# A change to a kernel

A Trainium2 kernel in Tile. Each change is traced through the code before it is run; then its result is given, and at the end why.

## The inputs

From the reference program:

~~~python
kernel_name = 'mk_macaron_d1_jaxref_r8_2745a8'
_drawn_inputs = setup_inputs
def setup_inputs(seed: int=0):
    np.random.seed(seed)
    _w = jnp.asarray
    def _L0_attn_setup():
        import jax, jax.numpy as jnp
        import numpy as np
        import math
        HIDDEN = 256
        NUM_HEADS = 16
        HEAD_SIZE = HIDDEN // NUM_HEADS
        BATCH = 2
        SEQ = 256
        key = jax.random.key(seed)
        k_x, k_wq, k_bq, k_wo, k_bo = jax.random.split(key, 5)
        scale_in = 1.0 / math.sqrt(HIDDEN)
        return {'x': jax.random.normal(k_x, (BATCH, SEQ, HIDDEN), dtype=jnp.float32), 'Wqkv': jax.random.normal(k_wq, (HIDDEN, 3 * HIDDEN), dtype=jnp.float32) * scale_in, 'bqkv': jax.random.normal(k_bq, (3 * HIDDEN,), dtype=jnp.float32) * 0.01, 'Wo': jax.random.normal(k_wo, (HIDDEN, HIDDEN), dtype=jnp.float32) * scale_in, 'bo': jax.random.normal(k_bo, (HIDDEN,), dtype=jnp.float32) * 0.01}
    _L0_attn_in = _L0_attn_setup()
    def _L0_ffn_setup():
        import jax, jax.numpy as jnp
        import numpy as np
        HIDDEN = 256
        N_EXPERTS = 8
        N_SHARED = 2
        TOP_K = 2
        MOE_FF = 176
        SHARED_FF = N_SHARED * MOE_FF
        SCALE = 2.5
        BATCH, SEQ = (2, 128)
        key = jax.random.key(seed)
        ks = jax.random.split(key, 8)
        s = 0.02
        return {'hidden_states': jax.random.normal(ks[0], (BATCH, SEQ, HIDDEN), jnp.float32), 'gate_w': jax.random.normal(ks[1], (N_EXPERTS, HIDDEN), jnp.float32) * s, 'shared_wg': jax.random.normal(ks[2], (SHARED_FF, HIDDEN), jnp.float32) * s, 'shared_wu': jax.random.normal(ks[3], (SHARED_FF, HIDDEN), jnp.float32) * s, 'shared_wd': jax.random.normal(ks[4], (HIDDEN, SHARED_FF), jnp.float32) * s, 'exp_wg': jax.random.normal(ks[5], (N_EXPERTS, MOE_FF, HIDDEN), jnp.float32) * s, 'exp_wu': jax.random.normal(ks[6], (N_EXPERTS, MOE_FF, HIDDEN), jnp.float32) * s, 'exp_wd': jax.random.normal(ks[7], (N_EXPERTS, HIDDEN, MOE_FF), jnp.float32) * s}
    _L0_ffn_in = _L0_ffn_setup()
    _d = {'L0_attn_x': _L0_attn_in['x'], 'L0_attn_Wqkv': _L0_attn_in['Wqkv'], 'L0_attn_bqkv': _L0_attn_in['bqkv'], 'L0_attn_Wo': _L0_attn_in['Wo'], 'L0_attn_bo': _L0_attn_in['bo'], 'L0_ffn_gate_w': _L0_ffn_in['gate_w'], 'L0_ffn_shared_wg': _L0_ffn_in['shared_wg'], 'L0_ffn_shared_wu': _L0_ffn_in['shared_wu'], 'L0_ffn_shared_wd': _L0_ffn_in['shared_wd'], 'L0_ffn_exp_wg': _L0_ffn_in['exp_wg'], 'L0_ffn_exp_wu': _L0_ffn_in['exp_wu'], 'L0_ffn_exp_wd': _L0_ffn_in['exp_wd']}
    _x0 = _d['L0_attn_x']
    _d['L0_attn_x'] = jax.random.normal(jax.random.fold_in(jax.random.key(seed), 1), (4, 512, 256), dtype=_x0.dtype)
    del _x0
    return _d
def setup_inputs(seed=0):
    import zlib
    import numpy as np
    out = dict(_drawn_inputs(seed))
    spreads = {}
    factors = {'L0_attn_bqkv': 4.878,
     'L0_attn_bo': 5.872,
     'L0_ffn_gate_w': 8.569,
     'L0_ffn_shared_wg': 2.893,
     'L0_ffn_shared_wu': 2.862,
     'L0_ffn_shared_wd': 2.857,
     'L0_ffn_exp_wg': 2.721,
     'L0_ffn_exp_wu': 2.692,
     'L0_ffn_exp_wd': 2.679}
    for name, (base, spread) in spreads.items():
        noise = np.random.default_rng([zlib.crc32(name.encode()), seed]).standard_normal(out[name].shape)
        drawn = base * np.exp(spread * noise) if base else spread * noise
        out[name] = jnp.asarray(drawn.astype(out[name].dtype))
    for name, factor in factors.items():
        out[name] = (out[name] * factor).astype(out[name].dtype)
    return out
~~~

## The kernel

This version passes the check below. Parts that the changes do not touch are left out, as marked.

~~~python
from contextlib import ExitStack
import concourse.bass as bass
import concourse.tile as tile
from concourse import mybir
from concourse.masks import make_causal_mask, make_identity, make_lower_triangular
from concourse._compat import with_exitstack
F32 = mybir.dt.float32
I32 = mybir.dt.int32
U32 = mybir.dt.uint32
PE = mybir.EngineType.PE
SP = mybir.EngineType.SP
AF = mybir.ActivationFunctionType
ALU = mybir.AluOpType
AX = mybir.AxisListType
PSUM = bass.MemoryType.PSUM
DRAM = bass.MemoryType.DRAM
P = 128
B = 4
S = 512
D = 256
NT = S // P
KD = D // P
# ... lines 23 to 25 left out
NH = 2
E = 8
FE = 176
FS = 352
NC = 3
G2 = 2 * FE
FH = FE // 2
T = B * S
# ... lines 34 to 40 stand in the diff
DROP = -1e30
BIG = 3e38
def rows_of(c):
    return min(P, FS - c * P)
@with_exitstack
def macaron(ctx: ExitStack, tc: tile.TileContext, x_in, wqkv_in, bqkv_in, wo_in, bo_in, gate_in,
            swg_in, swu_in, swd_in, egu_in, ewd_in, out):
    nc = tc.nc
    const = ctx.enter_context(tc.tile_pool(name="const", bufs=1))
    work = ctx.enter_context(tc.tile_pool(name="work", bufs=2))
    dram = ctx.enter_context(tc.tile_pool(name="dram", bufs=1, space=DRAM))
    ps = ctx.enter_context(tc.tile_pool(name="ps", bufs=2, space=PSUM))
    ctx.enter_context(tc.manual_schedule())
    def pair_of_banks(name):
        return ps.tile([P, 2, S], F32, tag="pair", name=name)
    def bank(name, tag="single"):
        return ps.tile([P, S], F32, tag=tag, name=name)
    def dense(name):
        return bank(name, "dense")
    xs = [const.tile([P, NT, D], F32, name=f"x{b}") for b in range(B)]
    def load_x(b, eng):
        eng.dma_start(out=xs[b], in_=x_in[b].rearrange("(n p) d -> p n d", p=P))
    gw = const.tile([P, KD, E], F32, name="gw")
    wsg = const.tile([P, KD, FS], F32, name="wsg")
    wsu = const.tile([P, KD, FS], F32, name="wsu")
    wsd = const.tile([P, NC, D], F32, name="wsd")
    wgu = const.tile([P, KD, E * G2], F32, name="wgu")
    wd = const.tile([FH, 2, E * D], F32, name="wd")
    wqkv = const.tile([P, KD, 3 * D], F32, name="wqkv")
    wo = const.tile([P, KD, D], F32, name="wo")
    bv = const.tile([P, D], F32, name="bv")
    bo = const.tile([P, D], F32, name="bo")
    bqk = const.tile([P, 2, NH], F32, name="bqk")
# ... lines 74 to 82 left out
    for lo in (0, E * G2 // 2):
        hi = lo + E * G2 // 2
        nc.sync.dma_start(out=wgu[:, :, lo:hi], in_=egu_in[:, lo:hi].rearrange("(k p) f -> p k f", p=P))
# ... lines 86 to 88 left out
    nc.sync.dma_start(out=bv, in_=bqkv_in[2 * D:3 * D].partition_broadcast(P))
    nc.sync.dma_start(out=bo, in_=bo_in.partition_broadcast(P))
    with nc.allow_non_contiguous_dma(reason="512 biases, once"):
        nc.sync.dma_start(out=bqk, in_=bqkv_in[0:2 * D].rearrange("(s h p) -> p s h", s=2, h=NH))
    ident = const.tile([P, P], F32, name="ident")
    make_identity(nc, ident)
    power = const.tile([P, NT], F32, name="power")
    nc.vector.memset(power, -0.5)
    desc = const.tile([P, NT, E], F32, name="desc")
    for e in range(E):
        nc.vector.memset(desc[:, :, e:e + 1], float(E - e))
    triangle = const.tile([P, S], F32, name="triangle")
    nc.gpsimd.memset(triangle, 0.0)
    make_causal_mask(nc, triangle[:, S - P:S], mask_val=DROP)
    later = const.tile([P, P], F32, name="later")
    make_lower_triangular(nc, later, val=1.0, diag=False)
    ones = const.tile([P, P], F32, name="ones")
    nc.gpsimd.memset(ones, 1.0)
    nfloor = const.tile([P, NT], F32, name="nfloor")
    nc.gpsimd.memset(nfloor, -MASKED)
    nc.gpsimd.affine_select(
        out=nfloor, in_=nfloor, compare_op=ALU.not_equal, fill=BIG,
        base=-(S - 1), pattern=[[P, NT]], channel_multiplier=1,
    )
    def numbers(pool, name, pattern, base=0, channel=0):
        t = pool.tile([P] + [n for _, n in pattern], F32, name=name)
        nc.gpsimd.iota(t, pattern=pattern, base=base, channel_multiplier=channel,
                       allow_small_or_imprecise_dtypes=True)
# ... lines 117 to 124 stand in the diff
    nc.gpsimd.iota(blank[:, D:D + 1], pattern=[[0, 1]], base=T, channel_multiplier=1,
                   allow_small_or_imprecise_dtypes=True)
    nc.gpsimd.memset(blank[:, D + 1:D + 2], -1.0)
    ticked = const.tile([1, 1], F32, name="ticked")
# ... lines 129 to 138 stand in the diff
    extra = const.tile([P, 2], F32, name="extra")
    qscale = const.tile([P, 2], F32, name="qscale")
    qbias = const.tile([P, 2, NH], F32, name="qbias")
    kbias = const.tile([P, 2, NH], F32, name="kbias")
    def blanks():
        nc.gpsimd.memset(va, 0.0)
        nc.gpsimd.memset(va[:, :, :, 0:1], 1.0)
        for v in range(2):
            nc.gpsimd.memset(spread[v], 0.0)
    def constants():
        blocks = ident.rearrange("p (r c) -> p r c", c=32)
        for v in range(2):
            nc.vector.tensor_reduce(own[:, v:v + 1], blocks[:, :, 16 * v:16 * v + 16], AX.XY, ALU.add)
            at0 = 16 * (1 - v)
            nc.vector.tensor_reduce(extra[:, v:v + 1], blocks[:, :, at0:at0 + 1], AX.XY, ALU.add)
        nc.vector.tensor_scalar(qscale, extra, -0.25, 0.25, ALU.mult, ALU.add)
        for v in range(2):
            nc.vector.tensor_scalar(qbias[:, v], bqk[:, 0], qscale[:, v:v + 1], None, ALU.mult)
            nc.vector.tensor_scalar(
                kbias[:, v], bqk[:, 1], own[:, v:v + 1], extra[:, v:v + 1], ALU.mult, ALU.add
            )
    stats, roots, shifts, normed = {}, {}, {}, {}
    def measure(b, tiles=range(NT)):
        if tiles[0] == 0:
            stats[b] = work.tile([P, NT, 2], F32, tag="mv", name="mv", bufs=4)
        for t in tiles:
            st = work.tile([P, 6], F32, tag="st", name="st", bufs=4)
            nc.vector.bn_stats(st, xs[b][:, t, :])
            nc.vector.bn_aggr(stats[b][:, t, :], st)
    def root(b):
        rs = work.tile([P, NT], F32, tag="rs", name="rs", bufs=4)
        nc.gpsimd.tensor_scalar(rs, stats[b][:, :, 1], EPS, None, ALU.add)
        nc.gpsimd.tensor_tensor(rs, rs, power, ALU.pow)
        roots[b] = rs
    def offset(b):
        shift = work.tile([P, NT], F32, tag="nmr", name="nmr", bufs=4)
        nc.vector.scalar_tensor_tensor(shift, stats[b][:, :, 0], -1.0, roots[b], ALU.mult, ALU.mult)
        shifts[b] = shift
    def scale(b, tiles=range(NT), pool=None):
        if tiles[0] == 0:
            normed[b] = (pool or work).tile([P, NT, W], F32, tag="xn", name="xn", bufs=4 if pool else 2)
        for t in tiles:
            nc.scalar.activation(
                normed[b][:, t, 0:D], xs[b][:, t, :], AF.Identity,
                bias=shifts[b][:, t:t + 1], scale=roots[b][:, t:t + 1],
            )
    def transposed(src, k, dst):
        pt = dense("pt")
        for t in range(NT):
# ... lines 188 to 195 stand in the diff
        tc.add_to_no_dep_group(group, ins)
        members.append(ins)
    def tick():
        nc.gpsimd.memset(ticked, 0.0)
    def after(ins, others):
        for o in others:
            tc.add_manual_dep(ins, o.name, SYNC, reason="rows written through indices")
    def small(tag, shape=(P, NT, E)):
        return work.tile(list(shape), F32, tag=tag, name=tag)
    def over(v):
        return v.unsqueeze(2).to_broadcast([P, NT, E])
    def logits(b, half):
        if half == 0:
            tops[b] = {"pl": dense("pl")[:, 0:NT * E].rearrange("p (t e) -> p t e", e=E)}
        pl = tops[b]["pl"]
        for t in (2 * half, 2 * half + 1):
            for k in range(KD):
                nc.tensor.matmul(
                    pl[:, t, :], lhsT=rowsT[b][:, k, t * P:(t + 1) * P], rhs=gw[:, k, :],
                    start=(k == 0), stop=(k == KD - 1),
                )
    def sigmoid(b, i):
        r = tops[b]
        if i == 0:
            r["sc"] = small("r_sc")
            nc.vector.tensor_scalar(r["sc"], r["pl"], -80.0, None, ALU.max)
            nc.scalar.activation(r["sc"], r["sc"], AF.Exp, scale=-1.0)
        else:
            nc.vector.tensor_scalar(r["sc"], r["sc"], 1.0, None, ALU.add)
            nc.vector.reciprocal(r["sc"], r["sc"])
    def top(b, n):
        r = tops[b]
        if n == 0:
            r["best"] = small("r_best", (P, 2, NT))
            r["hot"] = small("r_hot", (P, 2, NT, E))
            src = r["sc"]
        else:
            src = small("r_rest")
            nc.vector.scalar_tensor_tensor(src, r["hot"][:, 0], -4.0, r["sc"], ALU.mult, ALU.add)
        m = r["best"][:, n]
        nc.vector.tensor_reduce(m, src, AX.X, ALU.max)
        eq = small("r_eq")
        nc.vector.tensor_tensor(eq, src, over(m), ALU.is_equal)
        nc.vector.tensor_tensor(eq, eq, desc, ALU.mult)
# ... lines 240 to 264 stand in the diff
        nc.tensor.matmul(pp, lhsT=ones, rhs=cum.rearrange("p t e -> p (t e)"), start=False, stop=True)
        row = small("r_row")
        nc.vector.tensor_tensor(row, pp.rearrange("p (t e) -> p t e", e=E), first_row, ALU.add)
        sel = small("r_sel", (P, 2, NT, E))
        nc.vector.tensor_tensor(sel, r["hot"], row.unsqueeze(1).to_broadcast([P, 2, NT, E]), ALU.mult)
        dest = small("r_dest", (P, 2, NT))
# ... lines 271 to 277 stand in the diff
        rec = small("r_rec", (P, NT))
        nc.vector.reciprocal(rec, den)
        g = work.tile([P, 2, NT], F32, tag="gate", name="gate", bufs=B + 1)
# ... lines 281 to 293 stand in the diff
        return nc.values_load(
# ... lines 295 to 354 stand in the diff
                    nc.tensor.transpose(pt[:, i, k], xb[:, i, k * P:(k + 1) * P], ident)
            xT = fp.tile([P, 2, KD, P], F32, tag="xT", name="xT", bufs=2)
# ... lines 357 to 365 stand in the diff
                to[:, 0:n], second[:, 0:n], float(T), xb[:, 0:n, D], ALU.mult, ALU.add
# ... lines 367 to 376 stand in the diff
                        start=(k == 0), stop=(k == KD - 1),
                    )
            a = fp.tile([P, 2, FE], F32, tag="ab", name="ab", bufs=2)
            nc.scalar.activation(a[:, 0:n], gu[:, 0:n, 0:FE], AF.Silu)
            hb = fp.tile([P, 2, FE], F32, tag="hb", name="hb", bufs=2)
# ... lines 382 to 388 stand in the diff
                    nc.tensor.transpose(pt[:, i, c], hb[:, i, c * FH:(c + 1) * FH], ident)
            hT = fp.tile([FH, 2, 2, P], F32, tag="hT", name="hT", bufs=2)
# ... lines 391 to 400 stand in the diff
                        start=(c == 0), stop=(c == 1),
                    )
            y = fp.tile([P, 2, D], F32, tag="yb", name="yb", bufs=3)
# ... lines 404 to 415 stand in the diff
            if s + AHEAD < N:
                load(s + AHEAD)
# ... lines 418 to 451 stand in the diff
            in_=xs[b][:, 2 * q:2 * q + 2],
        )
    hs, halves, pending, waiting = {}, {}, [], []
    UNITS = NC + 2
    def shared(b, i, silu):
        xnT = rowsT[b]
        if i < NC:
            c, m = i, rows_of(i)
            gs = pair_of_banks("gs")
            for n, w in ((0, wsg), (1, wsu)):
                for k in range(KD):
                    nc.tensor.matmul(
                        gs[:m, n], lhsT=w[:, k, c * P:c * P + m], rhs=xnT[:, k, :],
                        start=(k == 0), stop=(k == KD - 1),
                    )
            def gated():
                h = hs[b, c] = work.tile([P, S], F32, tag="h", name="h", bufs=NC + 1)
# ... lines 469 to 471 left out
                else:
                    nc.scalar.activation(h[:m], gs[:m, 0], AF.Tanh, scale=0.5)
                    nc.vector.scalar_tensor_tensor(h[:m], h[:m], 1.0, gs[:m, 0], ALU.add, ALU.mult)
                nc.vector.tensor_tensor(h[:m], h[:m], gs[:m, 1], ALU.mult)
            return gated
        q = i - NC
        po = dense("po").rearrange("p (i d) -> p i d", d=D)
        for i in range(2):
            t = 2 * q + i
            for c in range(NC):
                m = rows_of(c)
                nc.tensor.matmul(
                    po[:, i, :], lhsT=hs[b, c][:m, t * P:(t + 1) * P], rhs=wsd[:m, c, :],
                    start=(c == 0), stop=(c == NC - 1),
                )
        def added():
            xv = xs[b][:, 2 * q:2 * q + 2, :]
            nc.vector.scalar_tensor_tensor(xv, po, halves[b], xv, ALU.mult, ALU.add)
        return added
    def flush():
        while pending:
            pending.pop(0)()
    def fill(silu=True, lag=1):
        flush()
        pending.append(shared(*waiting.pop(0), silu))
        if not lag:
            flush()
    def wait_with(b):
        waiting.extend((b, i) for i in range(UNITS))
    LEAD = 10
    PER = 2 * NT
    TILES = [0, 3, 2, 1]
    def attention(ap, beside):
        xnTs, qs, ks, mxs, oTs, prs, os = {}, {}, {}, {}, {}, {}, {}
        wes, sums, ats, aTs, avs = {}, {}, {}, {}, {}
        def turn_in(b, k):
            if k == 0:
                xnTs[b] = work.tile([P, KD, S], F32, tag="xnT", name="xnT")
            transposed(normed[b], k, xnTs[b])
        def project(b, half, s):
            xnT = xnTs[b]
            pq = dense("pq")
            for k in range(KD):
                c0 = s * D + half * P
                nc.tensor.matmul(
                    pq, lhsT=wqkv[:, k, c0:c0 + P], rhs=xnT[:, k, :], start=(k == 0), stop=(k == KD - 1)
                )
            name = ("qT", "kT")[s]
            to = ap.tile([P, 2, S], F32, tag=name, name=name, bufs=3)
            for v in range(2):
                if s == 0:
                    nc.vector.tensor_scalar(
                        to[:, v], pq, qscale[:, v:v + 1], qbias[:, v, half:half + 1], ALU.mult, ALU.add
                    )
                else:
                    nc.scalar.activation(
                        to[:, v], pq, AF.Identity, bias=kbias[:, v, half:half + 1], scale=own[:, v:v + 1]
                    )
            (qs, ks)[s][b, half] = to
        def values(b, i):
            xnT = xnTs[b]
# ... lines 533 to 554 left out
        def rows(r):
            return slice(32 * r, 32 * r + 32)
        def max_pair(w, pair):
            b, g, t = w // 16, w // 4 % 4, TILES[w % 4]
            half, v, n = g // 2, g % 2, (t + 1) * P
# ... lines 560 to 587 left out
        def exp_pair(w, pair):
            b, g, c = w // 16, w // 4 % 4, w % 4
            half, v, n = g // 2, g % 2, S - c * P
# ... lines 591 to 605 left out
        def weigh(j, part):
            b, g = j // 4, j % 4
            if part == 0:
                avs[j] = dense("av")
            av = avs[j]
            for c in (2 * part, 2 * part + 1):
                pr = prs.pop(4 * j + c)
                for r in range(4):
                    nc.tensor.matmul(
                        av[rows(r), c * P:S], lhsT=va[:, c, 4 * g + r, :], rhs=pr[:, r],
                        start=(c == 0), stop=(c == NT - 1),
                    )
            if part == 1:
                if g == 0:
                    oTs[b] = ap.tile([P, NG, S], F32, tag="oT", name="oT")
                nc.scalar.copy(oTs[b][:, g, :], av)
# ... lines 622 to 640 left out
                ats[b] = ap.tile([P, NT, D], F32, tag="at", name="at")
# ... lines 642 to 652 left out
        def turn(b, k):
            if k == 0:
                aTs[b] = work.tile([P, KD, S], F32, tag="fT", name="aT")
            transposed(ats[b], k, aTs[b])
        def output(b, i):
            aT = aTs[b]
            py = dense("py").rearrange("p (j d) -> p j d", d=D)
# ... lines 660 to 666 left out
            xv = xs[b][:, 2 * i:2 * i + 2]
            nc.vector.tensor_tensor(xv, xv, py, ALU.add)
        def at_round(s, f, *args):
            beside.setdefault(s, []).append((f, args))
        NW = 16 * B
        for b in range(B):
            r0 = 4 * PER * b
            last = b == B - 1
            if b > 0:
                for s, f, *args in (
# ... lines 677 to 679 left out
                ):
                    at_round(r0 + s, f, b, *args)
            for s, f, *args in (
                (7, behind), (9, bias, 0), (11, bias, 1), (22, masked_weight),
                (24, masked, 0), (26, masked, 1), (28, masked, 2), (30, masked, 3),
            ):
                at_round(r0 + s, f, b, *args)
            if not last:
                for s, f, *args in (
                    (36, normalize, 0), (37, normalize, 1), (38, normalize, 2), (39, normalize, 3),
                    (41, turn, 0), (42, turn, 1), (44, output, 0), (45, output, 1),
                ):
                    at_round(r0 + s, f, b, *args)
        for j in range(4 * B):
            at_round(PER * j + PER - 1 - LEAD, spread_out, j)
            at_round(PER * j - 2, shift, j)
            if j < 4 * B - 1:
                at_round(PER * j + 8, weigh, j, 0)
                at_round(PER * j + 10, weigh, j, 1)
        def run(first, end):
            for s in range(first, end):
# ... lines 701 to 705 left out
                for f, args in beside.get(s, []):
                    f(*args)
        fetch(0, 0)
        fill()
        for t in (0, 1):
            merge(0, 0, t)
            measure(0, (t,))
        for i in range(NT, 2 * NT):
            weighted(0, 0, i)
            joined(0, 0, i)
        fill()
        measure(0, (2, 3))
        root(0)
        fill()
        offset(0)
        scale(0)
        for k in range(KD):
            turn_in(0, k)
        project(0, 0, 0)
        project(0, 0, 1)
        at_round(-9, fill)
        at_round(-7, flush)
        at_round(-7, project, 0, 1, 0)
        at_round(-5, project, 0, 1, 1)
        at_round(-3, values, 0, 0)
        at_round(-1, values, 0, 1)
# ... lines 732 to 753 stand in the diff
        fill()
# ... lines 755 to 763 stand in the diff
        transposed(normed[b], k, rowsT[b])
    def start(fp):
        def turned(b):
            for k in range(KD):
                turn_out(b, k, None if b == B - 1 else fp)
        def scored(b):
            for half in range(2):
                logits(b, half)
        def choose(b):
# ... lines 773 to 785 stand in the diff
        def units(n):
            for _ in range(n):
                fill()
        for b in range(B):
            wait_with(b)
        measure(0)
        root(0)
        measure(1, (0, 1))
        offset(0)
        scale(0, pool=fp)
        measure(1, (2, 3))
        root(1)
        blanks()
        turned(0)
        offset(1)
        scale(1, pool=fp)
# ... lines 802 to 807 stand in the diff
        units(1)
        offset(2)
        scale(2, pool=fp)
# ... lines 811 to 818 stand in the diff
        offset(3)
        scale(3, pool=fp)
        units(1)
        scatter(1)
        scored(2)
        sigmoid(2, 0)
        units(1)
        choose(2)
        units(1)
        turned(3)
        scatter(2)
        scored(3)
        sigmoid(3, 0)
        units(1)
        choose(3)
        units(1)
# ... lines 835 to 846 stand in the diff
    def fetch_kept(b):
# ... lines 848 to 854 stand in the diff
    for b in range(1, B):
        r0 = 8 * NT * b
        at_round(r0 - 41, fetch, 0, b)
        for i in range(2 * NT):
            at_round(r0 - 36 + i, weighted, 0, b, i)
            at_round(r0 - 35 + i, joined, 0, b, i)
        for t in range(NT):
            at_round(r0 - 28 + t, measure, b, (t,))
        at_round(r0 - 24, root, b)
        at_round(r0 - 22, offset, b)
        for i in range(2):
            at_round(r0 - 20 + i, scale, b, (2 * i, 2 * i + 1))
    for b in range(B - 1):
        r0 = 8 * NT * b
        for t in range(NT):
            at_round(r0 + 46 + t, measure, b, (t,))
        at_round(r0 + 50, root, b)
        at_round(r0 + 52, offset, b)
        for i in range(2):
            at_round(r0 + 53 + i, scale, b, (2 * i, 2 * i + 1))
            at_round(r0 + 55 + i, turn_out, b, i)
            at_round(r0 + 59 + i, logits, b, i)
        at_round(r0 + 61, sigmoid, b, 0)
        at_round(r0 + 62, sigmoid, b, 1)
# ... lines 879 to 890 stand in the diff
    at_round(89, keep, 1)
    at_round(104, fetch_kept, 1)
    at_round(117, wait_with, 1)
    for s in (118, 121, 124, 127):
        at_round(s, fill, False)
    at_round(127, wait_with, 2)
    at_round(127, wait_with, 3)
    with tc.tile_pool(name="attention", bufs=1) as ap:
# ... lines 899 to 939 stand in the diff
    from concourse.bass_utils import run_bass_kernel_spmd
    a = {k.split("_", 1)[1]: np.asarray(v) for k, v in inputs.items()}
    heads = np.arange(D).reshape(NH, 4, 2, HD).transpose(0, 2, 1, 3).reshape(D)
    cols = np.concatenate([np.arange(2 * D), 2 * D + heads])
    given = {
        "x": a["attn_x"],
        "wqkv": a["attn_Wqkv"][:, cols],
# ... lines 947 to 949 left out
        "gate": a["ffn_gate_w"].T,
        "swg": a["ffn_shared_wg"].T,
        "swu": a["ffn_shared_wu"].T,
        "swd": a["ffn_shared_wd"].T,
        "egu": np.concatenate([a["ffn_exp_wg"], a["ffn_exp_wu"]], axis=1).reshape(E * G2, D).T,
        "ewd": a["ffn_exp_wd"].transpose(2, 0, 1).reshape(FE, E * D),
    }
    nc = bacc.Bacc("TRN2", target_bir_lowering=False, num_devices=1)
    arrays, args = {}, []
    for name, v in given.items():
        v = np.ascontiguousarray(v)
        arrays[f"in_{name}"] = v
        args.append(nc.dram_tensor(f"in_{name}", v.shape, mybir.dt.from_np(v.dtype), kind="ExternalInput").ap())
    args.append(nc.dram_tensor("out", (B, S, D), F32, kind="ExternalOutput").ap())
    with tile.TileContext(nc) as tc:
        macaron(tc, *args)
    r = run_bass_kernel_spmd(nc, [arrays], core_ids=[0])
    return r.results[0]["out"]
~~~

## The check

Each version is built for the chip and then run in the instruction-level simulator with its race detector on. The run must end, and the outputs must be finite and agree with the reference within bounds. A version can fail by a data race, a semaphore race, a deadlock, NaN or inf, wrong values, a read of memory that it has not written, or a refusal by the build. The simulator fills memory that was never written with NaN and refuses most reads of bytes that still belong to an earlier tile. Tile gives a tile its slot at its first write; tiles of one tag take their slots in the order in which the code first writes them, while other ready work may be reordered; a deadlock over slots is found when the kernel is built.

## Change 1, to the kernel above

~~~diff
--- before.py
+++ after.py
@@ -34,7 +34,10 @@
 W = D + 16
 ROWS = T + P
 PADROW = E * ROWS
-NB = T * 2 // P + E - 1
+GROUPS = [range(B), range(B - 1), range(B - 1, B)]
+FIRST, MOST, LAST = range(3)
+NBS = [len(bs) * S * 2 // P + E - 1 for bs in GROUPS]
+NB = max(NBS)
 EPS = 1e-5
 SCALE = 2.5
 MASKED = -10000.0
@@ -117,8 +120,8 @@
         return t
     token = numbers(const, "token", [[P, B * NT]], channel=1)
     first_row = numbers(const, "first_row", [[0, NT], [ROWS, E]])
-    filled = numbers(const, "filled", [[0, E], [P, T // P]])
-    block = numbers(const, "block", [[1, NB], [0, E]])
+    filled = numbers(const, "filled", [[P, T // P]])
+    block = numbers(const, "block", [[1, NB]])
     block_row = numbers(const, "block_row", [[P, NB]])
     blank = const.tile([P, W], F32, name="blank")
     nc.gpsimd.memset(blank, 0.0)
@@ -129,10 +132,9 @@
     warm = const.tile([P, 1], F32, name="warm")
     nc.scalar.activation(warm, ones[:, 0:1], AF.Exp)
     dispatched, returned = {}, {}
-    for layer in (0, 2):
-        dispatched[layer] = dram.tile([PADROW + P, W], F32, name=f"dispatched{layer}")
-        returned[layer] = dram.tile([2 * T, D], F32, name=f"returned{layer}")
-        nc.sync.dma_start(out=dispatched[layer][PADROW:PADROW + P, :], in_=blank)
+    for g in range(len(GROUPS)):
+        dispatched[g] = dram.tile([PADROW + P, W], F32, name=f"dispatched{g}")
+        returned[g] = dram.tile([2 * T, D], F32, name=f"returned{g}")
     va = const.tile([P, NT, H, 32], F32, name="va")
     spread = [const.tile([P, NT, 4, 32], F32, name=f"spread{v}") for v in range(2)]
     own = const.tile([P, 2], F32, name="own")
@@ -188,8 +190,8 @@
             nc.tensor.transpose(pt[:, t * P:(t + 1) * P], src[:, t, k * P:(k + 1) * P], ident)
         nc.scalar.copy(dst[:, k, :], pt)
     rowsT, counts, gates, tops = {}, {}, {}, {}
-    moves = {0: [], 2: []}
-    backs = {0: [], 2: []}
+    moves = [[] for _ in GROUPS]
+    backs = [[] for _ in GROUPS]
     SYNC = mybir.DependencyInfo(mybir.DependencyClass.Sync, mybir.DependencyReason.DATA)
     def apart(group, members, ins):
         tc.declare_no_dep(ins, group=group, reason="distinct rows")
@@ -240,25 +242,27 @@
         km = r[n] = small(f"r_km{n}", (P, NT))
         nc.vector.tensor_reduce(km, eq, AX.X, ALU.max)
         nc.vector.tensor_tensor(r["hot"][:, n], eq, over(km), ALU.is_equal)
-    def count(layer, b):
+    def count(group, b):
         r = tops[b]
         r["both"] = small("r_both")
         nc.vector.tensor_tensor(r["both"], r["hot"][:, 0], r["hot"][:, 1], ALU.add)
-        if b == 0:
-            counts[layer] = const.tile([P, B * NT + 1, E], F32, name=f"counts{layer}")
-            nc.vector.memset(counts[layer][:, 0], 0.0)
-        cum = counts[layer]
+        bs = GROUPS[group]
+        if b == bs[0]:
+            counts[group] = const.tile([P, len(bs) * NT + 1, E], F32, name=f"counts{group}")
+            nc.vector.memset(counts[group][:, 0], 0.0)
+        cum = counts[group]
         for t in range(NT):
-            n = b * NT + t
+            n = (b - bs[0]) * NT + t
             nc.vector.tensor_tensor(cum[:, n + 1], cum[:, n], r["both"][:, t], ALU.add)
     def label(b):
         xn = normed[b]
         nc.gpsimd.memset(xn[:, :, D + 2:W], 0.0)
         nc.gpsimd.tensor_copy(xn[:, :, D], token[:, NT * b:NT * (b + 1)])
         nc.gpsimd.tensor_copy(xn[:, :, D + 1], tops[b][0])
-    def rank(layer, b):
+    def rank(group, b):
         r = tops[b]
-        cum = counts[layer][:, b * NT:(b + 1) * NT]
+        n = (b - GROUPS[group][0]) * NT
+        cum = counts[group][:, n:n + NT]
         pp = dense("pp")[:, 0:NT * E]
         both = r["both"]
         nc.tensor.matmul(pp, lhsT=later, rhs=both.rearrange("p t e -> p (t e)"), start=True, stop=False)
@@ -271,7 +275,7 @@
         nc.vector.tensor_reduce(dest, sel, AX.X, ALU.add)
         at = r["at"] = work.tile([P, 2, NT], U32, tag="r_at", name="r_at")
         nc.vector.tensor_copy(at, dest)
-    def gate(layer, b):
+    def gate(group, b):
         best = tops[b]["best"]
         den = small("r_den", (P, NT))
         nc.vector.scalar_tensor_tensor(den, best[:, 0], 1e-20, best[:, 1], ALU.add, ALU.add)
@@ -281,13 +285,13 @@
         nc.vector.scalar_tensor_tensor(
             g, best, 0.5 * SCALE, rec.unsqueeze(1).to_broadcast([P, 2, NT]), ALU.mult, ALU.mult
         )
-        gates[layer, b] = g
-    def send(layer, b, i):
+        gates[group, b] = g
+    def send(group, b, i):
         t, n = i // 2, i % 2
         at = tops[b]["at"]
         tick()
-        apart(f"moved{layer}", moves[layer], nc.gpsimd.indirect_dma_start(
-            out=dispatched[layer][:], out_offset=bass.IndirectOffsetOnAxis(ap=at[:, n, t:t + 1], axis=0),
+        apart(f"moved{group}", moves[group], nc.gpsimd.indirect_dma_start(
+            out=dispatched[group][:], out_offset=bass.IndirectOffsetOnAxis(ap=at[:, n, t:t + 1], axis=0),
             in_=normed[b][:, t, :], in_offset=None,
         ).ins)
     def value(ap, engine, top):
@@ -295,60 +299,72 @@
             ap, engines=[engine], min_val=0, max_val=top,
             skip_runtime_bounds_check_because="the table is made from counts that add up to the tokens",
         )
-    def plan(fp, layer):
-        def small(name, shape, dt=F32):
-            return fp.tile(list(shape), dt, tag=name, name=name)
+    tables = {}
+    def plan(group, pool=None):
+        nb, tiles = NBS[group], len(GROUPS[group]) * NT
+        spare, used = None if pool else work.tile([P, S], F32, tag="h", name="spare", bufs=NC + 1), [0]
+        def small(name, shape, dt=F32, keep=False):
+            if pool or keep:
+                return (pool or work).tile(list(shape), dt, tag=f"p_{name}{group}", name=f"p_{name}", bufs=1)
+            n = shape[1] * (shape[2] if len(shape) > 2 else 1)
+            lo, used[0] = used[0], used[0] + n
+            t = spare[:, lo:lo + n]
+            return t.rearrange("p (a b) -> p a b", b=shape[2]) if len(shape) > 2 else t
         total = dense("total")[:, 0:E]
-        nc.tensor.matmul(total, lhsT=ones, rhs=counts[layer][:, B * NT], start=True, stop=True)
-        pads = small("p_pads", (P, E), I32)
+        nc.tensor.matmul(total, lhsT=ones, rhs=counts[group][:, tiles], start=True, stop=True)
+        apart(f"moved{group}", moves[group], nc.sync.dma_start(
+            out=dispatched[group][PADROW:PADROW + P, :], in_=blank
+        ).ins)
+        pads = small("pads", (P, E), I32, True)
         nc.vector.tensor_tensor(pads, total, first_row[:, 0], ALU.add)
         for e in range(E):
             r = value(pads[0:1, e:e + 1], SP, PADROW - P)
-            apart(f"moved{layer}", moves[layer], nc.sync.dma_start(
-                out=dispatched[layer][bass.ds(r, P), :], in_=blank
+            apart(f"moved{group}", moves[group], nc.sync.dma_start(
+                out=dispatched[group][bass.ds(r, P), :], in_=blank
             ).ins)
-        more = small("p_more", (P, E, T // P))
+        more = small("more", (P, E, tiles))
         nc.vector.tensor_tensor(
-            more, total.unsqueeze(2).to_broadcast([P, E, T // P]), filled, ALU.is_gt
+            more, total.unsqueeze(2).to_broadcast([P, E, tiles]),
+            filled[:, 0:tiles].unsqueeze(1).to_broadcast([P, E, tiles]), ALU.is_gt,
         )
-        need = small("p_need", (P, E))
+        need = small("need", (P, E))
         nc.vector.tensor_reduce(need, more, AX.X, ALU.add)
-        end = small("p_end", (P, E))
+        end = small("end", (P, E))
         nc.vector.tensor_tensor_scan(end, ones[:, 0:E], need, 0.0, ALU.mult, ALU.add)
-        ends = end.unsqueeze(1).to_broadcast([P, NB, E])
-        past = small("p_past", (P, NB, E))
-        nc.vector.tensor_tensor(past, block, ends, ALU.is_ge)
-        ex = small("p_ex", (P, NB))
+        ends = end.unsqueeze(1).to_broadcast([P, nb, E])
+        past = small("past", (P, nb, E))
+        nc.vector.tensor_tensor(past, block[:, 0:nb].unsqueeze(2).to_broadcast([P, nb, E]), ends, ALU.is_ge)
+        ex = small("ex", (P, nb))
         nc.vector.tensor_reduce(ex, past, AX.X, ALU.add)
         nc.vector.tensor_tensor(past, past, ends, ALU.mult)
-        st = small("p_st", (P, NB))
+        st = small("st", (P, nb))
         nc.vector.tensor_reduce(st, past, AX.X, ALU.max)
-        row = small("p_row", (P, NB))
-        nc.vector.scalar_tensor_tensor(row, st, -float(P), block_row, ALU.mult, ALU.add)
+        row = small("row", (P, nb))
+        nc.vector.scalar_tensor_tensor(row, st, -float(P), block_row[:, 0:nb], ALU.mult, ALU.add)
         nc.vector.scalar_tensor_tensor(row, ex, float(ROWS), row, ALU.mult, ALU.add)
-        rows_i = small("p_rows", (P, NB), I32)
+        rows_i = small("rows", (P, nb), I32, True)
         nc.vector.tensor_scalar(rows_i, row, float(PADROW), None, ALU.min)
-        gu_i = small("p_gu", (P, NB), I32)
+        gu_i = small("gu", (P, nb), I32, True)
         nc.vector.tensor_scalar(gu_i, ex, E - 1.0, float(G2), ALU.min, ALU.mult)
-        d_i = small("p_d", (P, NB), I32)
+        d_i = small("d", (P, nb), I32, True)
         nc.vector.tensor_scalar(d_i, ex, E - 1.0, float(D), ALU.min, ALU.mult)
-        number = small("p_number", (P, NB))
+        number = small("number", (P, nb), keep=True)
         nc.vector.tensor_scalar(number, ex, -1.0, float(E), ALU.mult, ALU.add)
-        return rows_i, gu_i, d_i, number
-    NPAIRS = (NB + 1) // 2
-    def experts(fp, layer, table, filled_steps):
-        rows_i, gu_i, d_i, number = table
-        pairs = [list(range(j, min(j + 2, NB))) for j in range(0, NB, 2)]
+        tables[group] = rows_i, gu_i, d_i, number
+    def experts(fp, groups, beside):
+        pairs = [(g, list(range(j, min(j + 2, NBS[g])))) for g in groups for j in range(0, NBS[g], 2)]
         xbs, ids, xTs, hbs, hTs = {}, {}, {}, {}, {}
         def load(p):
+            g, js = pairs[p]
             xb = fp.tile([P, 2, W], F32, tag="xb", name="xb", bufs=5)
-            for i, j in enumerate(pairs[p]):
-                r = value(rows_i[0:1, j:j + 1], SP, PADROW)
-                ins = nc.sync.dma_start(out=xb[:, i], in_=dispatched[layer][bass.ds(r, P), :]).ins
-                after(ins, moves[layer])
+            for i, j in enumerate(js):
+                r = value(tables[g][0][0:1, j:j + 1], SP, PADROW)
+                ins = nc.sync.dma_start(out=xb[:, i], in_=dispatched[g][bass.ds(r, P), :]).ins
+                after(ins, moves[g])
             xbs[p] = xb
         def turn_rows(p):
-            xb, n = xbs.pop(p), len(pairs[p])
+            g, js = pairs[p]
+            xb, n, j = xbs.pop(p), len(js), js[0]
             pt = bank("xt").rearrange("p (i k q) -> p i k q", i=2, k=KD)
             for i in range(n):
                 for k in range(KD):
@@ -357,9 +373,8 @@
             nc.scalar.copy(xT[:, 0:n], pt[:, 0:n])
             xTs[p] = xT
             second = fp.tile([P, 2], F32, tag="second", name="second", bufs=3)
-            j = pairs[p][0]
             nc.vector.tensor_tensor(
-                second[:, 0:n], xb[:, 0:n, D + 1], number[:, j:j + n], ALU.not_equal
+                second[:, 0:n], xb[:, 0:n, D + 1], tables[g][3][:, j:j + n], ALU.not_equal
             )
             to = fp.tile([P, 2], U32, tag="to", name="to", bufs=6)
             nc.vector.scalar_tensor_tensor(
@@ -367,10 +382,11 @@
             )
             ids[p] = to
         def gate_up(p):
-            xT, n = xTs.pop(p), len(pairs[p])
+            g, js = pairs[p]
+            xT, n = xTs.pop(p), len(js)
             gu = pair_of_banks("gu")
-            for i, j in enumerate(pairs[p]):
-                o = value(gu_i[0:1, j:j + 1], PE, (E - 1) * G2)
+            for i, j in enumerate(js):
+                o = value(tables[g][1][0:1, j:j + 1], PE, (E - 1) * G2)
                 for k in range(KD):
                     nc.tensor.matmul(
                         gu[:, i, 0:G2], lhsT=xT[:, i, k], rhs=wgu[:, k, bass.ds(o, G2)],
@@ -382,7 +398,7 @@
             nc.vector.tensor_tensor(hb[:, 0:n], a[:, 0:n], gu[:, 0:n, FE:G2], ALU.mult)
             hbs[p] = hb
         def turn_hidden(p):
-            hb, n = hbs.pop(p), len(pairs[p])
+            hb, n = hbs.pop(p), len(pairs[p][1])
             pt = dense("ht")[0:FH].rearrange("p (i c q) -> p i c q", i=2, c=2)
             for i in range(n):
                 for c in range(2):
@@ -391,10 +407,11 @@
             nc.vector.tensor_copy(hT[:, 0:n], pt[:, 0:n])
             hTs[p] = hT
         def down(p):
-            hT, n, to = hTs.pop(p), len(pairs[p]), ids.pop(p)
+            g, js = pairs[p]
+            hT, n, to = hTs.pop(p), len(js), ids.pop(p)
             py = bank("yb").rearrange("p (i d) -> p i d", d=D)
-            for i, j in enumerate(pairs[p]):
-                o = value(d_i[0:1, j:j + 1], PE, (E - 1) * D)
+            for i, j in enumerate(js):
+                o = value(tables[g][2][0:1, j:j + 1], PE, (E - 1) * D)
                 for c in range(2):
                     nc.tensor.matmul(
                         py[:, i], lhsT=hT[:, i, c], rhs=wd[:, c, bass.ds(o, D)],
@@ -404,12 +421,12 @@
             nc.scalar.copy(y[:, 0:n], py[:, 0:n])
             for i in range(n):
                 tick()
-                apart(f"back{layer}", backs[layer], nc.gpsimd.indirect_dma_start(
-                    out=returned[layer][:], out_offset=bass.IndirectOffsetOnAxis(ap=to[:, i:i + 1], axis=0),
+                apart(f"back{g}", backs[g], nc.gpsimd.indirect_dma_start(
+                    out=returned[g][:], out_offset=bass.IndirectOffsetOnAxis(ap=to[:, i:i + 1], axis=0),
                     in_=y[:, i], in_offset=None, bounds_check=2 * T - 1, oob_is_err=False,
                 ).ins)
         AHEAD = 3
-        N = NPAIRS
+        N = len(pairs)
         for p in range(AHEAD):
             load(p)
         for s in range(N + 3):
@@ -418,34 +435,34 @@
             for f, p in ((turn_rows, s), (gate_up, s - 1), (turn_hidden, s - 2), (down, s - 3)):
                 if 0 <= p < N:
                     f(p)
-            if s in filled_steps:
-                fill()
+            for f, *args in beside.get(s, ()):
+                f(*args)
     fetched = {}
-    def fetch(layer, b, pool=None):
-        ys = fetched[layer, b] = (pool or work).tile(
+    def fetch(group, b, pool=None, both=False):
+        ys = fetched[group, b] = (pool or work).tile(
             [P, 2, NT, D], F32, tag="ys", name="ys", bufs=B if pool else 1
         )
         for q in range(NT // 2):
             for n in range(2):
                 lo = n * T + b * S + 2 * q * P
-                ins = (nc.scalar if pool and n else nc.sync).dma_start(
+                ins = (nc.scalar if both and n else nc.sync).dma_start(
                     out=ys[:, n, 2 * q:2 * q + 2],
-                    in_=returned[layer][lo:lo + 2 * P, :].rearrange("(t p) d -> p t d", p=P),
+                    in_=returned[group][lo:lo + 2 * P, :].rearrange("(t p) d -> p t d", p=P),
                 ).ins
-                after(ins, backs[layer])
-    def merge(layer, b, t):
+                after(ins, backs[group])
+    def merge(group, b, t):
         for n in range(2):
             nc.vector.scalar_tensor_tensor(
-                xs[b][:, t], fetched[layer, b][:, n, t], gates[layer, b][:, n, t:t + 1], xs[b][:, t],
+                xs[b][:, t], fetched[group, b][:, n, t], gates[group, b][:, n, t:t + 1], xs[b][:, t],
                 ALU.mult, ALU.add,
             )
-    def weighted(layer, b, i):
+    def weighted(group, b, i):
         t, n = i // 2, i % 2
-        y = fetched[layer, b][:, n, t]
-        nc.scalar.mul(y, y, gates[layer, b][:, n, t:t + 1])
-    def joined(layer, b, i):
+        y = fetched[group, b][:, n, t]
+        nc.scalar.mul(y, y, gates[group, b][:, n, t:t + 1])
+    def joined(group, b, i):
         t, n = i // 2, i % 2
-        nc.gpsimd.tensor_tensor(xs[b][:, t], xs[b][:, t], fetched[layer, b][:, n, t], ALU.add)
+        nc.gpsimd.tensor_tensor(xs[b][:, t], xs[b][:, t], fetched[group, b][:, n, t], ALU.add)
     def store(b, q):
         nc.sync.dma_start(
             out=out[b, 2 * q * P:(2 * q + 2) * P, :].rearrange("(n p) d -> p n d", p=P),
@@ -732,22 +749,24 @@
         run(-LEAD, 2 * NW)
         b, j = B - 1, 4 * B - 1
         top(b - 1, 1)
-        count(2, b - 1)
+        count(MOST, b - 1)
         label(b - 1)
         weigh(j, 0)
         fill()
+        rank(MOST, b - 1)
+        for i in range(2 * NT):
+            send(MOST, b - 1, i)
+        gate(MOST, b - 1)
         weigh(j, 1)
+        fill()
         normalize(b, 0)
         normalize(b, 1)
-        rank(2, b - 1)
-        for i in range(2 * NT):
-            send(2, b - 1, i)
-        gate(2, b - 1)
-        fill()
         normalize(b, 2)
         normalize(b, 3)
+        fill()
         for k in range(KD):
             turn(b, k)
+        plan(MOST)
         fill()
         output(b, 0)
         measure(b, (0, 1))
@@ -755,9 +774,6 @@
         output(b, 1)
         measure(b, (2, 3))
         root(b)
-        fill()
-        offset(b)
-        scale(b)
     def turn_out(b, k, pool=None, tag="fT"):
         if k == 0:
             rowsT[b] = (pool or work).tile([P, KD, S], F32, tag=tag, name="fT", bufs=B - 1 if pool else 2)
@@ -773,13 +789,13 @@
             sigmoid(b, 1)
             for n in range(2):
                 top(b, n)
-            count(0, b)
+            count(FIRST, b)
             label(b)
         def scatter(b):
-            rank(0, b)
+            rank(FIRST, b)
             for i in range(2 * NT):
-                send(0, b, i)
-            gate(0, b)
+                send(FIRST, b, i)
+            gate(FIRST, b)
         def wide(n):
             for _ in range(n):
                 fill(True)
@@ -802,6 +818,8 @@
         scored(0)
         measure(2)
         root(2)
+        measure(3)
+        root(3)
         sigmoid(0, 0)
         turned(1)
         choose(0)
@@ -811,8 +829,6 @@
         scored(1)
         scatter(0)
         sigmoid(1, 0)
-        measure(3)
-        root(3)
         units(1)
         choose(1)
         turned(2)
@@ -835,12 +851,11 @@
         scatter(3)
         units(1)
         flush()
-        table = plan(fp, 0)
+        plan(FIRST, fp)
         units(2)
         constants()
         units(3)
         flush()
-        return table
     kept = dram.tile([P, KD, S], F32, name="kept")
     def keep(b):
         nc.sync.dma_start(out=kept, in_=rowsT[b])
@@ -848,7 +863,9 @@
         rowsT[b] = work.tile([P, KD, S], F32, tag="xnT", name="kT")
         nc.sync.dma_start(out=rowsT[b], in_=kept)
     with tc.tile_pool(name="experts0", bufs=1) as fp:
-        experts(fp, 0, start(fp), (NPAIRS, NPAIRS + 1, NPAIRS + 2))
+        start(fp)
+        n = (NBS[FIRST] + 1) // 2
+        experts(fp, [FIRST], {s: [(fill,)] for s in (n, n + 1, n + 2)})
     beside = {}
     def at_round(s, f, *args):
         beside.setdefault(s, []).append((f, args))
@@ -879,12 +896,12 @@
         at_round(r0 + 63, top, b, 0)
         if b < B - 2:
             at_round(r0 + 64, top, b, 1)
-            at_round(r0 + 65, count, 2, b)
+            at_round(r0 + 65, count, MOST, b)
             at_round(r0 + 65, label, b)
-            at_round(r0 + 67, rank, 2, b)
+            at_round(r0 + 67, rank, MOST, b)
             for i in range(2 * NT):
-                at_round(r0 + 68 + i, send, 2, b, i)
-            at_round(r0 + 77, gate, 2, b)
+                at_round(r0 + 68 + i, send, MOST, b, i)
+            at_round(r0 + 77, gate, MOST, b)
     at_round(59, wait_with, 0)
     for s in (63, 67, 71, 75, 79):
         at_round(s, fill, False, 0)
@@ -899,41 +916,45 @@
         attention(ap, beside)
     with tc.tile_pool(name="experts2", bufs=1) as fp:
         b = B - 1
-        fill()
+        steps = {}
+        def at_step(s, f, *args):
+            steps.setdefault(s, []).append((f, *args))
+        at_step(0, offset, b)
+        at_step(0, scale, b)
+        at_step(1, fill)
         for k in range(KD):
-            turn_out(b, k, tag="xnT")
+            at_step(2, turn_out, b, k, None, "xnT")
         for half in range(2):
-            logits(b, half)
-        sigmoid(b, 0)
-        fill()
-        sigmoid(b, 1)
+            at_step(3, logits, b, half)
+        at_step(4, sigmoid, b, 0)
+        at_step(5, sigmoid, b, 1)
         for n in range(2):
-            top(b, n)
-        count(2, b)
-        label(b)
-        fill()
-        rank(2, b)
+            at_step(5 + n, top, b, n)
+        at_step(6, count, LAST, b)
+        at_step(6, label, b)
+        at_step(7, rank, LAST, b)
         for i in range(2 * NT):
-            send(2, b, i)
-        gate(2, b)
-        fill()
-        flush()
-        table = plan(fp, 2)
-        fill()
-        experts(fp, 2, table, (0,))
-        flush()
-        for b in range(B):
-            fetch(2, b, fp)
-        for b in range(B):
-            for q in range(NT // 2):
-                merge(2, b, 2 * q)
-                if q == 0:
-                    merge(2, b, 1)
-                else:
-                    for i in (2 * NT - 2, 2 * NT - 1):
-                        weighted(2, b, i)
-                        joined(2, b, i)
-                store(b, q)
+            at_step(8 + i // 2, send, LAST, b, i)
+        at_step(8, gate, LAST, b)
+        at_step(9, plan, LAST, fp)
+        for s in (10, 11, 12, 13, 14):
+            at_step(s, fill)
+        at_step(15, flush)
+        n = (NBS[MOST] + 1) // 2 + 2
+        for c in range(B - 1):
+            at_step(n + c, fetch, MOST, c, fp)
+            for t in range(NT):
+                at_step(n + 2 + 2 * c + t // 2, merge, MOST, c, t)
+                if t % 2:
+                    at_step(n + 2 + 2 * c + t // 2, store, c, t // 2)
+        experts(fp, [MOST, LAST], steps)
+        fetch(LAST, b, fp, True)
+        for q in range(NT // 2):
+            merge(LAST, b, 2 * q)
+            for i in (4 * q + 2, 4 * q + 3):
+                weighted(LAST, b, i)
+                joined(LAST, b, i)
+            store(b, q)
 def kernel(**inputs):
     import numpy as np
     import concourse.bacc as bacc
~~~

### Trace

1. Hunks in order.
- Constants: `GROUPS`, and `NBS` = 4·512·2/128+7 = 39, 3·8+7 = 31, 8+7 = 15; `NB` stays 39.
- `filled` becomes [P,16], `block` [P,39].
- DRAM: three `dispatched`/`returned` pairs; the PADROW write moves into `plan`.
- `moves`, `backs`, `counts`, `gates` are keyed by group; `count` and `rank` index relative to the group.
- `plan`: optional pool, a `spare` tile of tag "h", new work tags `p_*1`, PSUM tag "dense" for `total`.
- `experts`: pairs over several groups, and a `beside` table in place of fill steps.
- `fetch`, `merge`, `weighted`, `joined`: renamed keys, and a `both` flag for the queue.
- Attention tail: `rank`, `send`, `gate` of MOST move between `weigh(j, 0)` and `weigh(j, 1)`; fills move; `plan(MOST)` is added.
- `start`: `measure(3)`, `root(3)` move earlier.
- Last phase: batch 3's routing runs beside the MOST experts; MOST merges and stores run beside the LAST experts.

2. Indices. `count(LAST, 3)` has bs[0] = 3, so n = 0..3 in a tile of 5 columns; `plan` reads column 4, which t = 3 writes. MOST has 13 columns; batch 2 writes 9..12 and `plan` reads 12. `rank(LAST, 3)` takes columns 0:4. `token` stays global, so `returned` rows n·2048 + b·512 are what `fetch` reads. Blank rows carry id T+p and slot -1, which gives an index of at least 2T, dropped by `bounds_check=2 * T - 1`. These agree.

3. Does `spare` fit, and is it written before it is read? MOST: more 8·12 = 96, need 8, end 8, past 31·8 = 248, ex, st, row 31 each: 453 of 512 floats. Each range is written by the instruction that names it before any read. `pads`, `rows`, `gu`, `d`, `number` are kept in their own tags; `experts` reads the last four later. The broadcasts `filled[:, 0:tiles].unsqueeze(1)` and `block[:, 0:nb].unsqueeze(2)` give [P,E,tiles] and [P,nb,E], matching the other operands. `const` loses about 1.5 KiB and `work` gains five small tiles, so no sum is needed.

4. Do LAST loads see all dispatched rows? MOST has 16 pairs (p 0..15), LAST 8 (p 16..23), N = 24. `load(16)` runs at s = 13. LAST sends run at steps 8..11 and `plan(LAST)` at 9, so `tables[2]` and every entry of `moves[2]` exist by then, and `after(ins, moves[g])` names them all. Pads and sends write distinct rows: a pad starts at first_row + total. Closed.

5. Do the early fetches see all MOST results? n = 16+2 = 18. At s = 18 `down(15)` runs in the inner loop before `beside`, so `backs[1]` is complete when `fetch(MOST, 0)` walks it. The last merges stand at step 18+2+4+1 = 25, inside range(27). Batch 2's last shared addition is flushed at step 10, before its store. Closed.

6. Fill count. The rounds use 5 units of batch 0 and 4 of batch 1; 11 remain. New tail: after `weigh(j, 0)`, after `weigh(j, 1)`, after the normalizations, after `plan(MOST)`, and after `output(b, 0)`: 5. Then step 1, and steps 10..14: 11. `waiting` does not run dry. Batch 3's units start at step 10, after `turn_out` at step 2. "h" slots: three h tiles of batch 2 plus `spare` make 4 = NC+1, so that tag closes.

7. "dense" slots: two banks (pool `bufs=2`; pair 4 + single 2 + dense 2 = 8 banks). Which tiles are live when `rank(MOST, b - 1)` runs?
- Round 127 issues batch 1's unit 3, a `po`, left pending (lag 1).
- `weigh(j, 0)` sets `avs[j] = dense("av")` and writes it. Live: po3, av.
- `fill()` flushes po3's addition, then issues unit 4 with a new `dense("po")`. Live: av, po4.
- `rank` next asks `pp = dense("pp")`, with both slots held.

What frees them? `av` is read by `nc.scalar.copy(oTs[b][:, g, :], av)` in `weigh(j, 1)`, whose matmuls follow `rank` in the code. po4 is read by `added`, which runs in the `fill()` after `weigh(j, 1)`. Before the change, `weigh(j, 1)` came before `rank`, so `pp` had the slot of `av`.

8. Is that a cycle? TensorE: the first `pp` matmul waits for a slot, and the later weigh matmuls stand behind it. VectorE: `tensor_tensor(row, pp, ...)` waits for `pp`, and po4's `scalar_tensor_tensor(xv, po, ...)` stands behind it. If each engine keeps the code's order, neither release can be reached. The Trainium skill page on TensorE says matmuls start and complete in program order, and that ScalarE and VectorE are strict FIFO, so the chip cannot step around it once the order is fixed. The build could: po4's addition needs nothing from `pp`, and Tile may move other ready work forward. The kernel enters `tc.manual_schedule()`, which by its name keeps the code's order. That is read from the name only.

9. Does the same pattern occur again? Step 1's `fill` is the sixth tail unit: batch 2's unit 4, another `po`. Nothing flushes until step 10's fill. So one dense slot is held for steps 1..10. At step 3 `logits` takes `pl` in the other slot, and `sigmoid(b, 0)`, its only reader, is placed in step 4's `beside`. Step 4 first runs `turn_hidden(2)`, which asks `dense("ht")`: po and `pl` hold both slots. VectorE's `tensor_copy(hT...)` waits for `ht`, and the read of `pl` stands behind it. This is a second cycle under code order. Before the change, no dense tile was requested between `logits` and `sigmoid` in this phase, and the next fill then flushed the pending po.

10. Other dense uses. Step 7 `pp` and step 9 `total` are each consumed by VectorE work issued in their own call; one free slot suffices. Steps 13 to 15: po and `ht` alternate, each released by work issued earlier. In the tail, `total` follows the pair unit of fill 3, so both slots can come free. These close.

11. Weighing. Values, row coverage, DRAM order and the fill count all hold. The two dense-bank cycles are the only faults found; the tail one comes first. In the printed lines of the old tail and last phase, a third dense tile was not requested while two were held by later code, which suits an order kept as written. If ready work may pass a blocked first write, po4's addition frees the bank and the kernel passes. Under the manual schedule, the forecast is a slot deadlock found at build, at `rank(MOST, b - 1)`.

Verdict before the run: it deadlocks (chance of passing: 32 in 100).

### Result

The version deadlocked.

~~~text
DeadlockException: Deadlock detected!
Tile pp_5229 (needed by I-5230, InstMatmult from kernel.py::268) is waiting for a slot of tag 'dense' of pool 'ps' (bufs=2); all of that tag's slots are held by av_5212, po_5222.
If the tiles on a line above must be live at the same time, raise bufs= for their tag or give some of them another tag.
  line 985, in kernel: with tile.TileContext(nc) as tc:
~~~

## Trying a fix

Step 7 found it: `pp_5229` is the `pp` of `rank(MOST, b - 1)`, and `av_5212` and `po_5222` hold both "dense" slots. The order kept is the code's. Step 9's hold is the same slip, so both `po` units need their addition issued at once.

~~~diff
--- before.py
+++ after.py
@@ -753,5 +753,5 @@
         label(b - 1)
         weigh(j, 0)
-        fill()
+        fill(lag=0)
         rank(MOST, b - 1)
         for i in range(2 * NT):
@@ -922,5 +922,5 @@
         at_step(0, offset, b)
         at_step(0, scale, b)
-        at_step(1, fill)
+        at_step(1, fill, True, 0)
         for k in range(KD):
             at_step(2, turn_out, b, k, None, "xnT")
~~~

With `lag=0`, `added` reads `po` before `rank` asks for `pp`, which then needs only the slot beside `av`. From step 2 the pending list is empty, so `pl` and `ht` have one slot each. The unit count stays 11 and the sums are unchanged. The deadlock may have hidden a race among the three groups' indirect rows; the counts and orders recounted show none. Chance of passing: 82 in 100.

The patched version passed the check.

The run confirms that the patched version builds and passes; it was not run on a chip. The patch removes the cycle that the message reports. It gives up the lag between each of two `po` units and its addition. "Need their addition issued at once" is too strong for the first: `weigh(j, 1)` before `rank` would free `av` instead. No run tested the step 1 hunk alone, so its need is not proven.

## Why change 1 failed

The rule comes from the code and the message together: tag "dense" has two slots, each held until its last reader, and the readers of `av` and `po` kept their written places behind `rank`. That `tc.manual_schedule()` is what keeps them there is inferred from its name. A third tile cannot be first written while the readers that would free both slots stand behind work that waits for that tile. Before the change, `weigh(j, 1)` and its copy out of `av` preceded `rank`, which protected these lines.

On a chip. The build stops while the instructions are being ordered, so no program exists and nothing reaches a chip.

The trace in hindsight. Steps 7 and 8 decided it. Step 8 left open whether the order is kept, read "from the name only"; the result settles that the build did not move the `po` addition ahead.

Step 9 names a second cycle at step 4 of the last phase. The failing version stopped earlier, so this was not run. The patched version does not have it: `at_step(1, fill, True, 0)` issues the addition before `logits` takes `pl`.

The fill recount holds, and the patch leaves it alone: 5 in the tail, then 1 and 5, which is 11.

To carry over. When a block that takes a slot of a tag is moved or added under a manual schedule, list the tiles of that tag still held at that point and find where each one's last reader is issued, closures left in a pending list included; if all slots are held and each of those readers stands behind work that waits for the new tile, the build deadlocks.
